# A change to a kernel

A Trainium2 kernel in raw Bass. Each change is traced through the code before it is run; then its result is given, and at the end why.

## The inputs

From the reference program:

~~~python
kernel_name = 'mk_macaron_d1_jaxref_r8_386d3d'
_drawn_inputs = setup_inputs
def setup_inputs(seed: int=0):
    np.random.seed(seed)
    _w = jnp.asarray
    def _L0_attn_setup():
        import jax, jax.numpy as jnp
        import numpy as np
        HEADS = 16
        DIM_HEADS = 64
        NUM_BUCKETS = 32
        MAX_DISTANCE = 128
        def _relative_position_bucket(rel_pos, num_buckets=NUM_BUCKETS, max_distance=MAX_DISTANCE):
            n = jnp.maximum(-rel_pos, 0)
            max_exact = num_buckets // 2
            is_small = n < max_exact
            nf = jnp.maximum(n, 1).astype(jnp.float32)
            val_if_large = max_exact + (jnp.log(nf / max_exact) / np.log(max_distance / max_exact) * (num_buckets - max_exact)).astype(jnp.int32)
            val_if_large = jnp.minimum(val_if_large, num_buckets - 1)
            return jnp.where(is_small, n, val_if_large)
        key = jax.random.key(seed)
        ks = jax.random.split(key, 6)
        B, N, D = (2, 256, 128)
        inner = HEADS * DIM_HEADS
        x = jax.random.normal(ks[0], (B, N, D), dtype=jnp.float32)
        Wq = jax.random.normal(ks[1], (D, inner), dtype=jnp.float32) * 0.02
        Wkv = jax.random.normal(ks[2], (D, 2 * DIM_HEADS), dtype=jnp.float32) * 0.02
        Wout = jax.random.normal(ks[3], (inner, D), dtype=jnp.float32) * 0.02
        bout = jnp.zeros((D,), dtype=jnp.float32)
        rel_emb = jax.random.normal(ks[4], (NUM_BUCKETS, HEADS), dtype=jnp.float32) * 0.02
        return {'x': x, 'Wq': Wq, 'Wkv': Wkv, 'Wout': Wout, 'bout': bout, 'rel_emb': rel_emb}
    _L0_attn_in = _L0_attn_setup()
    def _L0_ffn_setup():
        import jax, jax.numpy as jnp
        import numpy as np
        E = 8
        K = 2
        D = 128
        key = jax.random.key(seed)
        k0, k1, k2, k3 = jax.random.split(key, 4)
        x = jax.random.normal(k0, (2, 256, D), dtype=jnp.float32)
        gate_w = jax.random.normal(k1, (D, E), dtype=jnp.float32) * 0.02
        fc_w = jax.random.normal(k2, (E, D, 4 * D), dtype=jnp.float32) * 0.02
        proj_w = jax.random.normal(k3, (E, 4 * D, D), dtype=jnp.float32) * 0.02
        return {'x': x, 'gate_w': gate_w, 'fc_w': fc_w, 'proj_w': proj_w}
    _L0_ffn_in = _L0_ffn_setup()
    _d = {'L0_attn_x': _L0_attn_in['x'], 'L0_attn_Wq': _L0_attn_in['Wq'], 'L0_attn_Wkv': _L0_attn_in['Wkv'], 'L0_attn_Wout': _L0_attn_in['Wout'], 'L0_attn_bout': _L0_attn_in['bout'], 'L0_attn_rel_emb': _L0_attn_in['rel_emb'], 'L0_ffn_gate_w': _L0_ffn_in['gate_w'], 'L0_ffn_fc_w': _L0_ffn_in['fc_w'], 'L0_ffn_proj_w': _L0_ffn_in['proj_w']}
    _x0 = _d['L0_attn_x']
    _d['L0_attn_x'] = jax.random.normal(jax.random.fold_in(jax.random.key(seed), 1), (8, 512, 128), dtype=_x0.dtype)
    del _x0
    return _d
def setup_inputs(seed=0):
    import zlib
    import numpy as np
    out = dict(_drawn_inputs(seed))
    spreads = {'L0_attn_bout': (0.0, 0.1)}
    factors = {'L0_attn_Wq': 8.0, 'L0_attn_Wkv': 3.43, 'L0_attn_Wout': 3.478, 'L0_attn_rel_emb': 8.0}
    for name, (base, spread) in spreads.items():
        noise = np.random.default_rng([zlib.crc32(name.encode()), seed]).standard_normal(out[name].shape)
        drawn = base * np.exp(spread * noise) if base else spread * noise
        out[name] = jnp.asarray(drawn.astype(out[name].dtype))
    for name, factor in factors.items():
        out[name] = (out[name] * factor).astype(out[name].dtype)
    return out
~~~

## The kernel

This version passes the check below. Parts that the changes do not touch are left out, as marked.

~~~python
from contextlib import ExitStack
import math
import numpy as np
import concourse.bass as bass
from concourse import mybir
P = 128
D = 128
BATCH, SEQ = 8, 512
TILES = BATCH * SEQ // P
E, TOPK, F = 8, 2, 512
FC = F // P
ETILES = TILES * TOPK + E
PAIRS = TILES * TOPK
H, DH = 16, 64
HG, NG = 4, 4
QT = SEQ // P
BUCKETS, MAX_DISTANCE = 32, 128
RING = 3
EPS = 1e-5
MASKED = -3.0e38
LAG_AV = 2.0
LAG_Y = 0.9
LAG_R = 0.6
LEAD = 7.0
TAIL = 2.0
U_FIX = 0.0
S_FIX = 1.1
K_AT = -0.7
K_GAP = 1.4
Q_AT = -2.1
Q0_AT = 2.0
Q_GAP = 1.1
XT_AT = 1.1
LN_AT = 6.4
V_AT = -2.1
LATER = {("S", "act"): 0.6, ("T", "dve"): 1.15, ("T", "act"): 0.5, ("Y", "dve"): 0.3, ("S", "dve"): 0.1,
# ... lines 37 to 43 left out
ALU = mybir.AluOpType
ACT = mybir.ActivationFunctionType
AX = mybir.AxisListType.X
ds = bass.ds
def bucket(n):
    exact = BUCKETS // 2
    if n < exact:
        return n
    large = exact + int(math.log(n / exact) / math.log(MAX_DISTANCE / exact) * (BUCKETS - exact))
    return min(large, BUCKETS - 1)
def bucket_runs():
    runs = []
    for n in range(SEQ):
        if runs and runs[-1][0] == bucket(n):
            runs[-1][2] = n + 1
        else:
            runs.append([bucket(n), n, n + 1])
    return runs
def build(nc, x, Wq, Wkv, Wout, bout, rel_emb, gate_w, fc_w, proj_w, out):
    ctx = ExitStack()
    with ctx:
        def sb(name, shape, dt=F32):
            return ctx.enter_context(nc.sbuf_tensor(name, shape, dt))
        def sem(name):
            return ctx.enter_context(nc.semaphore(name))
        xn_dram = [nc.dram_tensor(f"xn_dram{r}", [TILES * P, D], F32).ap() for r in range(2)]
        y2_dram = [nc.dram_tensor(f"y2_dram{r}", [TILES * P * TOPK, D], F32).ap() for r in range(2)]
        ROW = SEQ + P
        bias_dram = nc.dram_tensor("bias_dram", [H, P, ROW], F32).ap()
        x_sb = sb("x_sb", [P, TILES, D])
        ident = sb("ident", [P, P])
        ones_bf = sb("ones_bf", [P, P], BF16)
        before = sb("before", [P, P], BF16)
# ... lines 77 to 79 left out
        rev8 = sb("rev8", [P, E])
        tile_start = sb("tile_start", [P, ETILES])
        gate_sb = sb("gate_sb", [P, E])
        w1_sb = sb("w1_sb", [P, E, F])
        w2_sb = sb("w2_sb", [P, E, FC, D])
        wqs = sb("wqs", [P, 2, H * DH], F32R)
# ... lines 86 to 99 left out
        with ffn:
            def fb(name, shape, dt=F32):
                return ffn.enter_context(nc.sbuf_tensor(name, shape, dt))
            yo = fb("yo", [P, 4, D])
            xngT = fb("xngT", [P, 2, 4 * P])
            lg = fb("lg", [P, TILES, E])
# ... lines 106 to 119 left out
            posf = fb("posf", [P, 2, PAIRS])
            tilef = fb("tilef", [P, PAIRS])
            in_tile = fb("in_tile", [P, PAIRS, P], BF16)
            which = fb("which", [P, PAIRS, 2, ETILES], BF16)
            inv = fb("inv", [P, 2, ETILES])
            invt = fb("invt", [P, 2, ETILES])
            sidx = fb("sidx", [P, ETILES], I32)
            gidx = fb("gidx", [P, ETILES], I32)
            etf = fb("etf", [P, ETILES])
            etile = fb("etile", [P, ETILES], I32)
            wtmp = fb("wtmp", [P, 2, TILES])
            xr = fb("xr", [P, 4, D])
            xrT = fb("xrT", [P, 2, P])
            hg = fb("hg", [P, 2, F])
            ecmp = hg[:].rearrange("p a f -> p (a f)")[:, 0:ETILES * E].rearrange("p (t e) -> p t e", e=E)
            hT = fb("hT", [P, 2, F])
            xn = in_tile[:].bitcast(F32).rearrange("p a b -> p (a b)").rearrange("p (t d) -> p t d", d=D)
            yc = in_tile[:].bitcast(F32).rearrange("p a b -> p (a b)").rearrange(
                "p (u q d) -> p u q d", u=4, q=4)
            rawq = which[:, 0:28, :, :].bitcast(F32).rearrange("p a b c -> p (a b c)")[:, 0:H * DH]
            rawkv = xr[:, 0, :]
            embT = fb("embT", [H, BUCKETS])
            brow = hg[0:H, :, :].rearrange("p a f -> p (a f)")[:, 0:SEQ + P]
        att = ExitStack()
        with att:
            def ab(name, shape, dt=F32):
                return att.enter_context(nc.sbuf_tensor(name, shape, dt))
            xa = ab("xa", [P, QT, D])
# ... lines 148 to 159 left out
        bank = [ctx.enter_context(nc.psum_tensor(f"bank{i}", [P, 512], F32)) for i in range(8)]
# ... lines 161 to 174 left out
        lg_diff, lg_exp, hot_done, prefix_ps, onehot_done, inv_ps, route_done = (
            sem(n) for n in ("lg_diff", "lg_exp", "hot_done", "prefix_ps", "onehot_done", "inv_ps", "route_done"))
        xrT_ps, xrT_done, up_ps, gelu_done, hT_ps, hT_done, y_ps, yo_done = (
            sem(n) for n in ("xrT_ps", "xrT_done", "up_ps", "gelu_done", "hT_ps", "hT_done", "y_ps", "yo_done"))
        y2_in = [sem(f"y2_in{i}") for i in range(4)]
        out_done = sem("out_done")
        comb1, combined = sem("comb1"), sem("combined")
        weights_done, pool_comb, pool_combined = sem("weights_done"), sem("pool_comb"), sem("pool_combined")
        xa_done, misc_ps, misc_hi, misc_free, proj_ps, proj_done, s_ps, s_done, exp_done, rsum_done, norm_done = (
            sem(n) for n in ("xa_done", "misc_ps", "misc_hi", "misc_free", "proj_ps", "proj_done", "s_ps", "s_done", "exp_done",
                             "rsum_done", "norm_done"))
        pt_ps, ph_done, pl_done, av_ps, bout_done, ot_done = (
            sem(n) for n in ("pt_ps", "ph_done", "pl_done", "av_ps", "bout_done", "ot_done"))
        block = ctx.enter_context(nc.Block())
        LAST = ETILES + 6
        def landed(r, k):
            return (r * ETILES // 4 + k // 4 + 1) * 16
        carriers = {}
        def apart(eng):
            eng.reg_alu(carriers[eng], carriers[eng], 1, op=ALU.bitwise_and)
        def carrier(eng):
            carriers[eng] = eng.alloc_register("carrier")
            eng.reg_mov(carriers[eng], 1)
        def carried(eng):
            eng.wait_ge(const_done, carriers[eng])
        def on(k, lag):
            return 0 <= k - lag < ETILES
        def attention_plan():
            span = [U_FIX + t + 1 for t in range(QT)]
            group = sum(span)
            start = [n // QT * group + sum(span[:n % QT]) for n in range(NG * QT)]
            period = NG * group + TAIL
            plan = [(V_AT, ("V", 0))]
            for n, at in enumerate(start):
                t = n % QT
                for jj in range(t + 1):
                    when = at + jj * span[t] / (t + 1)
                    plan.append((when, ("T", n, jj)))
                    plan.append((when + LAG_AV, ("AV", n, jj)))
                plan.append((when + LAG_AV + 0.01, ("O", n)))
                plan.append((when + LAG_AV + LAG_Y, ("Y", n)))
            def lead(at, task):
                plan.append((at + period, (task[0], 1) + task[2:]) if at < 0 else (at, task))
            lead(2 * group - LEAD + LN_AT - period, ("LN", 0))
            lead(3 * group - LEAD + XT_AT - period, ("xT", 0))
            for g in range(NG):
                for c in range(2):
                    at = g * group - LEAD + Q_AT + Q_GAP * c if g else 3 * group - LEAD + Q0_AT + Q_GAP * c - period
                    lead(at, ("Q", 0, g, c))
            lead(-LEAD + K_AT, ("K", 0))
            weight = [S_FIX + (t + 1) for t in range(QT)]
            for g in range(NG):
                a, z = g * group - LEAD + (K_GAP if g == 0 else 0), (g + 1) * group - LEAD
                for t in range(QT):
                    for h in range(HG):
                        done = sum(weight[:t]) + weight[t] * (h + 0.5) / HG
                        lead(a + (z - a) * done / sum(weight), ("S", 0, g * QT + t, h))
                    lead(a + (z - a) * sum(weight[:t + 1]) / sum(weight) + LAG_R, ("R", 0, g * QT + t))
            return sorted(plan, key=lambda x: x[0])
        def prologue_plan(plan):
            ahead = [x for _, x in plan if x[0] in AHEAD and x[1] == 1]
            return [(float(i), (x[0], 0) + x[2:]) for i, x in enumerate(ahead)]
        AHEAD = ("LN", "xT", "K", "Q", "S", "R")
        PLAN = attention_plan()
        FIRST = prologue_plan(PLAN)
        FINAL = [x for x in PLAN if not (x[1][0] in AHEAD and x[1][1] == 1)]
        USERS = ("xT", "K", "V", "Q")
        HIGHS = {"xT": 1, "K": 1, "V": 1, "Q": 2}
        def tally(plan):
            m = hi = 0
            out = []
            for _, x in plan:
                out.append((m, hi))
                if x[0] in USERS:
                    m, hi = m + 1, hi + HIGHS[x[0]]
            return out, m, hi
        TALLY, NM, NHI = tally(PLAN)
        _, PRE, PREHI = tally(FIRST)
        NS = NG * QT * HG
        NU = NG * QT
        NB = NG * QT * (QT + 1) // 2
        def walk(plan, b, engine):
            counts, _, _ = tally(plan)
            order = sorted(range(len(plan)), key=lambda i: plan[i][0] + LATER.get((plan[i][1][0], engine), 0.0))
            for i in order:
                m, hi = counts[i]
                yield plan[i][1], (m if plan is FIRST else b * NM + (PRE + m)), (hi if plan is FIRST else b * NHI + (PREHI + hi))
        def place_of(plan, b, task):
            m = tally(plan)[0][[x for _, x in plan].index(task)][0] + 1
            return m if plan is FIRST else b * NM + (PRE + m)
        FRONTS = 3
        FRONT_BANK = [bank[0], bank[1], bank[7]]
        PT_BANK = [bank[2], bank[3], bank[4]]
        OT_BANK = [bank[5], bank[6]]
        def fronts(plan):
            return [x for _, x in plan if x[0] in USERS + ("S",)]
        assert len(fronts(PLAN)) % FRONTS == 0
        assert all(x[:2] == ("S", 1) for x in fronts(PLAN)[-FRONTS:])
        def front_bank(plan, task):
            turn = fronts(plan).index(task)
            return FRONT_BANK[(turn - len(fronts(plan)) if plan is FIRST else turn) % FRONTS]
        def front_free(plan, b, task):
            turn = fronts(plan).index(task) - FRONTS
            if turn < 0 and plan is FIRST:
                return None
            kind, nb, *rest = fronts(plan)[turn] if turn >= 0 else ("S", 0, *fronts(PLAN)[turn][2:])
            if kind == "S":
                return s_done, (b + nb) * NS + (HG * rest[0] + rest[1] + 1)
            return misc_free, place_of(plan, b, (kind, nb, *rest))
        def attention(eng, run):
            run(FIRST, 0)
            with eng.Fori(0, BATCH - 1) as b:
                run(PLAN, b)
            run(FINAL, BATCH - 1)
        def blk(n, jj):
            g, t = divmod(n, QT)
            return g * (QT * (QT + 1) // 2) + t * (t + 1) // 2 + jj
        @block.sync
        def _(sp):
# ... lines 294 to 296 left out
            for i in range(1, 4):
                sp.dma_start(x_sb[:, 8 * i:8 * i + 8, :], xt[:, 8 * i:8 * i + 8, :]).then_inc(x_in[i], 16)
            sp.dma_start(w1_sb[:], fc_w.rearrange("e d f -> d e f")).then_inc(w1_in, 16)
            sp.dma_start(w2_sb[:], proj_w.rearrange("e (c p) d -> p e c d", p=P)).then_inc(w2_in, 16)
            def bias_sp():
                sp.wait_ge(brow_done, 1)
                sp.dma_start(bias_dram, brow.unsqueeze(1).to_broadcast([H, P, ROW])).then_inc(brow_out, 16)
                sp.wait_ge(brow_out, 16)
                src = bass.AP(tensor=bias_dram.tensor, offset=bias_dram.offset + P - 1,
                              ap=[[ROW - 1, P], [P * ROW, H], [1, SEQ]])
                sp.dma_start(bias_tab[:], src).then_inc(bias_in, 16)
            def ffn_sp(r):
                xd = xn_dram[r].rearrange("(t p) d -> p t d", p=P)
                with sp.Fori(0, TILES // 8) as i:
                    sp.wait_ge(xn_done, i * 8 + (r * TILES + 8))
                    sp.dma_start(xd[:, ds(i * 8, 8), :], xn[:, ds(i * 8, 8), :]).then_inc(xn_out, 16)
                if r == 0:
                    bias_sp()
                for s in range(4):
                    sp.wait_ge(scattered[s], 4 * ETILES * (r + 1))
                yd = y2_dram[r].rearrange("(t p k) d -> p t (k d)", p=P, k=TOPK)
                for gi in range(4):
# ... lines 319 to 336 left out
        def _(gp):
            g = nc.gpsimd
            g.memset(ident[:], 0.0).then_inc(const_done, 1)
            g.memset(before[:], 1.0).then_inc(const_done, 1)
            g.memset(ones_bf[:], 1.0).then_inc(const_done, 1)
            gp.wait_ge(const_done, 3)
            g.affine_select(out=ident[:], in_=ident[:], compare_op=ALU.not_equal, fill=1.0,
                            base=0, pattern=[[-1, P]], channel_multiplier=1).then_inc(const_done, 1)
            g.affine_select(out=before[:], in_=before[:], compare_op=ALU.is_gt, fill=0.0,
# ... lines 346 to 350 left out
            g.iota(rev8[:], pattern=[[-1, E]], base=E, channel_multiplier=0, **iota).then_inc(const_done, 1)
            g.iota(tile_start[:], pattern=[[P, ETILES]], base=0, channel_multiplier=0, **iota).then_inc(const_done, 1)
            g.memset(eps_t[:], EPS).then_inc(const_done, 1)
            g.memset(scan[:, :, 0:17, :], 0.0).then_inc(const_done, 1)
# ... lines 355 to 368 left out
            def ffn_pool(r):
                k0 = r * ETILES
                if r:
                    gp.wait_ge(proj_done, BATCH * NU)
                    g.memset(scan[:, :, 0:17, :], 0.0).then_inc(const_done, 1)
                    g.memset(escan[:, :, 0:5], 0.0).then_inc(const_done, 1)
                for c in range(TOPK):
                    own = slice(c * TILES, (c + 1) * TILES)
                    gp.wait_ge(tiles_done, TOPK * r + c + 1)
                    g.tensor_tensor(out=which[:, own, 1, :], in0=which[:, own, 0, :],
                                    in1=tile_val[:, own].unsqueeze(2).to_broadcast([P, TILES, ETILES]),
                                    op=ALU.mult).then_inc(pool_onehot, 1)
                gp.wait_ge(xn_out, 64 * (r + 1))
                gp.wait_ge(route_done, r + 1)
                for k in range(LAST):
                    if on(k, 0):
                        if k >= 4:
                            gp.wait_ge(xrT_ps, k0 + k - 3)
                        g.indirect_dma_start(out=xr[:, k % 4, :], out_offset=None, in_=xn_dram[r],
                                             in_offset=bass.IndirectOffsetOnAxis(ap=gidx[:, k:k + 1], axis=0),
                                             ).then_inc(gathered[k % 4], 16)
                    if on(k, 6):
                        n = k - 6
                        gp.wait_ge(yo_done, k0 + n + 1)
                        g.indirect_dma_start(out=y2_dram[r], in_=yo[:, n % 4, :], in_offset=None,
                                             out_offset=bass.IndirectOffsetOnAxis(ap=sidx[:, n:n + 1], axis=0),
                                             bounds_check=TILES * P * TOPK - 1, oob_is_err=False).then_inc(scattered[n % 4], 16)
                gp.wait_ge(weights_done, r + 1)
                for i in range(TILES // 16):
                    own = slice(i * 16 + 12, i * 16 + 16)
                    gp.wait_ge(y2_in[3], (i + r * (TILES // 16) + 1) * 16)
                    for c, w in ((0, gw1), (1, gw2)):
                        part = yc[:, 3, :, c * D:(c + 1) * D]
                        g.tensor_tensor(out=part, in0=part, in1=w[:, own].unsqueeze(2).to_broadcast([P, 4, D]),
                                        op=ALU.mult).then_inc(pool_comb, 1)
# ... lines 404 to 408 left out
            def attention_pool(plan, b):
                for task, _, _ in walk(plan, b, "pool"):
                    if task[0] == "LN":
                        gp.wait_ge(xa_done, (b + (task[1] + 1)) * QT)
                        xb = x_sb[:, ds((b + task[1]) * QT, QT), :]
                        g.tensor_tensor(out=xb, in0=xb, in1=bout_sb[:].unsqueeze(1).to_broadcast([P, QT, D]),
                                        op=ALU.add).then_inc(bout_done, 1)
# ... lines 416 to 424 left out
        def _(act):
            a = nc.scalar
            def ln_act(r):
                act.wait_ge(const_done, 13)
                act.wait_ge(ln_var, r + 1)
                a.activation(lnt[:, 3, :], lnt[:, 2, :], ACT.Ln, bias=eps_t[:, 0:1]).then_inc(ln_ln, 1)
                act.wait_ge(ln_ln, 2 * r + 1)
                a.activation(lnt[:, 4, :], lnt[:, 3, :], ACT.Exp, scale=-0.5).then_inc(ln_ln, 1)
            def ffn_act(r):
                ln_act(2 * r)
                with act.Fori(0, TILES // 8) as i:
                    for u in range(2):
                        act.wait_ge(xnT_ps, r * (TILES // 4) + i * 2 + (u + 1))
                        a.activation(xngT[:, u, :], bank[u][:], ACT.Copy).then_inc(xnT_sb, 1)
                if r == 0:
                    act.wait_ge(wa_in, 96)
                    a.activation(wqs[:, 0, :], rawq, ACT.Copy).then_inc(split_hi, 1)
                    a.activation(wks[:, 0, 0:DH], rawkv[:, 0:DH], ACT.Copy).then_inc(split_hi, 1)
                    a.activation(wks[:, 0, DH:P], rawkv[:, 0:DH], ACT.Copy).then_inc(split_hi, 1)
                    a.activation(wvs[:, 0, :], rawkv[:, DH:P], ACT.Copy).then_inc(split_hi, 1)
                act.wait_ge(lg_diff, r + 1)
                a.activation(wtmp[:, 1, :], wtmp[:, 0, :], ACT.Exp).then_inc(lg_exp, 1)
                k0 = r * ETILES
                for k in range(LAST):
                    if on(k, 2):
                        n = k - 2
                        act.wait_ge(xrT_ps, k0 + n + 1)
                        if n >= 2:
                            act.wait_ge(up_ps, k0 + n - 1)
                        a.activation(xrT[:, n % 2, :], bank[n % 2][:, 0:P], ACT.Copy).then_inc(xrT_done, 1)
                    if on(k, 3):
                        n = k - 3
                        act.wait_ge(up_ps, k0 + n + 1)
                        if n >= 2:
                            act.wait_ge(hT_ps, k0 + n - 1)
                        a.activation(hg[:, n % 2, :], bank[2 + n % 2][:], ACT.Gelu).then_inc(gelu_done, 1)
            def attention_act(plan, b):
                for task, m, hi in walk(plan, b, "act"):
                    kind = task[0]
                    if kind in USERS:
                        front = front_bank(plan, task)
                    if kind in ("xT", "K", "V"):
                        act.wait_ge(misc_ps, m + 1)
                        dst = {"xT": xTh[:], "K": kst[:, 0, :], "V": vst[:, :, 0:DH]}[kind]
                        src = front[:, 0:QT * DH].rearrange("p (t d) -> p t d", d=DH) if kind == "V" else front[:]
                        a.activation(dst, src, ACT.Copy).then_inc(misc_hi, 1)
                    elif kind == "Q":
                        _, _, g, c = task
                        act.wait_ge(misc_ps, m + 1)
                        for o in range(2):
                            a.activation(qst[0:DH, g % 2, 2 * c + o, :], front[DH * o:DH * o + DH, :], ACT.Copy,
                                         scale=DH ** -0.5).then_inc(misc_hi, 1)
                    elif kind == "S":
                        _, nb, n, h = task
                        w = (n % QT + 1) * P
                        act.wait_ge(s_done, (b + nb) * NS + (HG * n + h + 1))
                        a.activation(prob[n % QT][:, h, :], prob[n % QT][:, h, :], ACT.Exp, scale=-1.0,
                                     bias=negmax[:, (HG * n + h) % 8:(HG * n + h) % 8 + 1],
                                     accum_out=lsum[:, n % 4, h:h + 1]).then_inc(exp_done, 1)
                    elif kind == "T":
                        _, n, jj = task
                        i = blk(n, jj)
                        act.wait_ge(pt_ps, b * NB + (i + 1))
                        if i >= RING:
                            act.wait_ge(av_ps, b * NB + (i - RING + 1))
                        a.activation(ph[:, i % RING, :], PT_BANK[i % 3][:], ACT.Copy).then_inc(ph_done, 1)
                    elif kind == "O":
                        n = task[1]
                        act.wait_ge(av_ps, b * NB + (blk(n, n % QT) + 1))
                        if n >= 2:
                            act.wait_ge(proj_ps, b * NU + (n - 1))
                        a.activation(ot[:, n % 2, :], OT_BANK[n % 2][:], ACT.Copy).then_inc(ot_done, 1)
            ffn_act(0)
            ln_act(1)
            attention(act, attention_act)
            ffn_act(1)
        @block.vector
        def _(dve):
            v = nc.vector
            carrier(dve)
            def step_done(ins):
                vstep[0] += 1
                ins.then_inc(dstep, 1)
                dve.wait_ge(dstep, vstep[0])
            def async_done(ins):
                vstep[0] += 1
                ins.then_inc(dstep, 1)
            def waited():
                dve.wait_ge(dstep, vstep[0])
            def tile_stats(t):
                v.bn_stats(out=stats[:, ds(t, 1), :].rearrange("p a s -> p (a s)"),
                           in_=x_sb[:, ds(t, 1), :].rearrange("p a d -> p (a d)")).then_inc(dstep, 1)
            def layer_norm_stats(r):
                if r < 2:
# ... lines 519 to 541 left out
            def bias_row():
                dve.wait_ge(wa_in, 96)
                async_done(v.memset(brow[:, SEQ:], MASKED))
                for k, n0, n1 in bucket_runs():
                    async_done(v.tensor_scalar(brow[:, SEQ - n1:SEQ - n0], embT[:, k:k + 1].to_broadcast([H, n1 - n0]),
                                               DH ** 0.5, None, ALU.mult))
                waited()
                v.engine_nop().then_inc(brow_done, 1)
            def routing(r):
# ... lines 551 to 607 left out
                for own in choices:
                    v.tensor_tensor(which[:, own, 0, :], tile_start[:].unsqueeze(1).to_broadcast([P, TILES, ETILES]),
                                    tilef[:, own].unsqueeze(2).to_broadcast([P, TILES, ETILES]),
                                    ALU.is_equal).then_inc(tiles_done, 1)
                for c, own in enumerate(choices):
# ... lines 613 to 618 left out
                if r == 0:
                    dve.wait_ge(brow_out, 16)
                step_done(v.tensor_tensor(ecmp, tile_start[:].unsqueeze(2).to_broadcast([P, ETILES, E]),
                                          ends[:].unsqueeze(1).to_broadcast([P, ETILES, E]), ALU.is_ge))
                step_done(v.tensor_reduce(out=etf[:], in_=ecmp[:, :, 0:E - 1], op=ALU.add, axis=AX))
                async_done(v.tensor_copy(etile[:], etf[:]))
                dve.wait_ge(lg_exp, r + 1)
                step_done(v.tensor_scalar(wtmp[:, 0, :], wtmp[:, 1, :], 2.0, 2.0, ALU.mult, ALU.add))
# ... lines 627 to 629 left out
                dve.wait_ge(inv_ps, r + 1)
                step_done(v.tensor_copy(inv[:].rearrange("p a b -> p (a b)"), bank[5][:, 0:2 * ETILES]))
                step_done(v.scalar_tensor_tensor(out=invt[:, 0, :], in0=inv[:, 1, :], scalar=2.0 * P, in1=inv[:, 0, :],
                                                 op0=ALU.mult, op1=ALU.add))
# ... lines 634 to 641 left out
            def ffn_dve(r):
                layer_norm_stats(2 * r)
                if r == 0:
                    dve.wait_ge(const_done, 13)
                with dve.Fori(0, TILES // 8) as i:
                    for u in range(8):
                        t = i * 8 + u
                        v.tensor_scalar(xn[:, ds(t, 1), :].rearrange("p a d -> p (a d)"),
                                        x_sb[:, ds(t, 1), :].rearrange("p a d -> p (a d)"),
                                        mean[:, ds(t, 1)], rstd[:, ds(t, 1)], ALU.subtract, ALU.mult).then_inc(xn_done, 1)
                if r == 0:
                    bias_row()
                routing(r)
                k0 = r * ETILES
                for k in range(LAST):
                    if on(k, 4):
                        n = k - 4
                        dve.wait_ge(hT_ps, k0 + n + 1)
                        if n >= 2:
                            dve.wait_ge(y_ps, k0 + n - 1)
                        v.tensor_copy(hT[:, n % 2, :], bank[4 + n % 2][:]).then_inc(hT_done, 1)
                    if on(k, 5):
                        n = k - 5
                        dve.wait_ge(y_ps, k0 + n + 1)
                        if n >= 4:
                            dve.wait_ge(scattered[n % 4], landed(r, n - 4))
                        v.tensor_copy(yo[:, n % 4, :], bank[6 + n % 2][:, 0:D]).then_inc(yo_done, 1)
                with dve.Fori(0, TILES // 16) as i:
                    for u in range(3):
                        dve.wait_ge(y2_in[u], (i + (r * (TILES // 16) + 1)) * 16)
                        for c, w in ((0, gw1), (1, gw2)):
                            for q in range(4):
                                t = i * 16 + (u * 4 + q)
                                xt = x_sb[:, ds(t, 1), :].rearrange("p a d -> p (a d)")
                                v.scalar_tensor_tensor(out=xt, in0=yc[:, u, q, c * D:(c + 1) * D], scalar=w[:, ds(t, 1)],
                                                       in1=xt, op0=ALU.mult, op1=ALU.add).then_inc(comb1 if c == 0 else combined, 1)
                            if c == 0:
                                dve.wait_ge(comb1, i * 12 + (r * (TILES * 3 // 4) + (u + 1) * 4))
            def attention_dve(plan, b):
                project_and_score(plan, b)
                if plan is not FIRST:
                    dve.wait_ge(proj_done, (b + 1) * NU)
                    for q in range(QT):
                        tile_stats(b * QT + q)
            def project_and_score(plan, b):
                for task, m, hi in walk(plan, b, "dve"):
# ... lines 688 to 690 left out
                    if kind == "LN":
                        for q in range(QT):
                            t = (b + task[1]) * QT + q
                            v.tensor_scalar(xa[:, q, :], x_sb[:, ds(t, 1), :].rearrange("p a d -> p (a d)"),
                                            mean[:, ds(t, 1)], rstd[:, ds(t, 1)], ALU.subtract, ALU.mult).then_inc(xa_done, 1)
                    elif kind in ("xT", "K", "V"):
                        dve.wait_ge(misc_hi, hi + 1)
# ... lines 698 to 701 left out
                    elif kind == "Q":
                        _, _, g, c = task
                        for o in range(2):
                            dve.wait_ge(misc_hi, hi + (o + 1))
                            ins = v.scalar_tensor_tensor(out=qst[DH:P, g % 2, 2 * c + o, :], in0=front[DH * o:DH * o + DH, :],
                                                         scalar=DH ** -0.5, in1=qst[0:DH, g % 2, 2 * c + o, :].bitcast(F32),
                                                         op0=ALU.mult, op1=ALU.subtract)
                        ins.then_inc(misc_free, 1)
                    elif kind == "Y":
                        n = task[1]
# ... lines 712 to 714 left out
                        else:
                            dve.wait_ge(proj_done, b * NU + (n - QT + 1))
                        xt = x_sb[:, ds(b * QT + n % QT, 1), :].rearrange("p a d -> p (a d)")
                        v.tensor_tensor(xt, xt, OT_BANK[n % 2][:, 0:D], ALU.add).then_inc(proj_done, 1)
                    elif kind == "S":
# ... lines 720 to 746 left out
            attention(dve, attention_dve)
            dve.wait_ge(proj_done, BATCH * NU)
            ffn_dve(1)
        @block.tensor
        def _(pe):
            t_ = nc.tensor
            pe.wait_ge(const_done, 13)
            pe.wait_ge(small_in, 16)
            def three(dst, hi, lo, mh, ml, first=True, last=True):
                t_.matmul(dst, hi, mh, start=first, stop=False)
                t_.matmul(dst, hi, ml, start=False, stop=False)
                return t_.matmul(dst, lo, mh, start=False, stop=last)
            expert = [pe.alloc_register(f"expert{i}") for i in range(4)]
            def expert_of(s):
                return pe.snap(expert[s % 4], min_val=0, max_val=E - 1)
            def ffn_pe(r):
                g0 = r * (TILES // 4)
                def transposes(gi, u):
                    pe.wait_ge(xn_done, r * TILES + gi * 4 + 4)
                    for q in range(4):
                        ins = t_.transpose(bank[u][:, q * P:(q + 1) * P], xn[:, gi * 4 + q, :], ident[:])
                    ins.then_inc(xnT_ps, 1)
                def logits(gi, u):
                    pe.wait_ge(xnT_sb, g0 + gi + 1)
                    for q in range(4):
                        t_.matmul(bank[2][:, (gi * 4 + q) * E:(gi * 4 + q + 1) * E], xngT[:, u, q * P:(q + 1) * P], gate_sb[:],
                                  start=True, stop=True).then_inc(logit_ps, 1)
                groups = TILES // 4
# ... lines 775 to 780 left out
                hot = ohb[:].rearrange("p t e -> p (t e)")
                t_.matmul(bank[3][:, 0:TILES * E], ones_bf[:], hot, start=True, stop=True)
                t_.matmul(bank[4][:, 0:TILES * E], before[:], hot, start=True, stop=True).then_inc(prefix_ps, 1)
                for c in range(PAIRS):
                    if c % TILES == 0:
                        pe.wait_ge(onehot_done, TOPK * r + c // TILES + 1)
                    ins = t_.matmul(bank[5][:, 0:2 * ETILES], in_tile[:, c, :], which[:, c, :, :].rearrange("p a b -> p (a b)"),
                                    start=(c == 0), stop=(c == PAIRS - 1))
                ins.then_inc(inv_ps, 1)
                pe.wait_ge(route_done, r + 1)
                if r == 0:
                    pe.wait_ge(w1_in, 16)
                    pe.wait_ge(w2_in, 16)
                k0 = r * ETILES
                for k in range(LAST):
                    if on(k, 2):
                        n = k - 2
                        pe.reg_load(expert[n % 4], etile[0:1, n:n + 1])
                        pe.wait_ge(gathered[n % 4], landed(r, n))
                        if n >= 2:
                            pe.wait_ge(xrT_done, k0 + n - 1)
                        t_.transpose(bank[n % 2][:, 0:P], xr[:, n % 4, :], ident[:]).then_inc(xrT_ps, 1)
                    if on(k, 3):
                        n = k - 3
                        e = expert_of(n)
                        pe.wait_ge(xrT_done, k0 + n + 1)
                        if n >= 2:
                            pe.wait_ge(gelu_done, k0 + n - 1)
                        t_.matmul(bank[2 + n % 2][:], xrT[:, n % 2, :], w1_sb[:, ds(e, 1), :].rearrange("p a f -> p (a f)"),
                                  start=True, stop=True).then_inc(up_ps, 1)
                    if on(k, 4):
                        n = k - 4
                        pe.wait_ge(gelu_done, k0 + n + 1)
                        if n >= 2:
                            pe.wait_ge(hT_done, k0 + n - 1)
                        for c in range(FC):
                            ins = t_.transpose(bank[4 + n % 2][:, c * P:(c + 1) * P], hg[:, n % 2, c * P:(c + 1) * P], ident[:])
                        ins.then_inc(hT_ps, 1)
                    if on(k, 5):
                        n = k - 5
                        e = expert_of(n)
                        pe.wait_ge(hT_done, k0 + n + 1)
                        if n >= 2:
                            pe.wait_ge(yo_done, k0 + n - 1)
                        for c in range(FC):
                            ins = t_.matmul(bank[6 + n % 2][:, 0:D], hT[:, n % 2, c * P:(c + 1) * P],
                                            w2_sb[:, ds(e, 1), c, :].rearrange("p a d -> p (a d)"),
                                            start=(c == 0), stop=(c == FC - 1))
                        ins.then_inc(y_ps, 1)
            def attention_pe(plan, b):
                for task, m, _ in walk(plan, b, "pe"):
                    kind = task[0]
                    if kind == "xT":
                        pe.wait_ge(xa_done, (b + (task[1] + 1)) * QT)
                    if kind in USERS + ("S",):
                        front = front_bank(plan, task)
                        free = front_free(plan, b, task)
                        if free:
# ... lines 839 to 841 left out
                    if kind == "xT":
                        for q in range(QT):
                            ins = t_.transpose(front[:, q * P:(q + 1) * P], xa[:, q, :], ident[:])
                    elif kind == "K":
                        ins = three(front[:], wks[:, 0, :], wks[:, 1, :], xTh[:], xTl[:])
                    elif kind == "V":
                        for q in range(QT):
                            c = slice(q * P, (q + 1) * P)
                            ins = three(front[:, q * DH:(q + 1) * DH], xTh[:, c], xTl[:, c], wvs[:, 0, :], wvs[:, 1, :])
                    elif kind == "Q":
                        _, _, g, c = task
                        c = slice((2 * g + c) * P, (2 * g + c + 1) * P)
                        ins = three(front[:], wqs[:, 0, c], wqs[:, 1, c], xTh[:], xTl[:])
                    elif kind == "Y":
                        n = task[1]
                        pe.wait_ge(ot_done, b * NU + (n + 1))
                        for h in range(HG):
                            ins = t_.matmul(OT_BANK[n % 2][:, 0:D], ot[:, n % 2, h * P:(h + 1) * P], wo_sb[:, HG * (n // QT) + h, :],
                                            start=(h == 0), stop=(h == HG - 1))
                        ins.then_inc(proj_ps, 1)
                    if kind in USERS:
                        ins.then_inc(misc_ps, 1)
                    elif kind == "S":
                        _, nb, n, h = task
# ... lines 866 to 872 left out
                        q = qst[:, g % 2, h, t * P:(t + 1) * P]
                        t_.matmul(front[:, 0:w], q, kst[:, 0, 0:w], start=True, stop=False)
                        t_.matmul(front[:, 0:w], q, kst[:, 1, 0:w], start=False, stop=True).then_inc(s_ps, 1)
                    elif kind == "T":
                        _, n, jj = task
# ... lines 878 to 882 left out
                        for h in range(HG):
                            ins = t_.transpose(PT_BANK[i % 3][:, h * P:(h + 1) * P], prob[n % QT][:, h, jj * P:(jj + 1) * P], ident[:])
                        ins.then_inc(pt_ps, 1)
                    elif kind == "AV":
                        _, n, jj = task
# ... lines 888 to 894 left out
                        pe.wait_ge(pl_done, b * NB + (i + 1))
                        t_.matmul(OT_BANK[n % 2][:], vst[:, jj, :], pl[:, i % RING, :], start=False, stop=(jj == n % QT)).then_inc(av_ps, 1)
            ffn_pe(0)
            pe.wait_ge(wa_in, 96)
            attention(pe, attention_pe)
            ffn_pe(1)
_INS = ["L0_attn_x", "L0_attn_Wq", "L0_attn_Wkv", "L0_attn_Wout", "L0_attn_bout", "L0_attn_rel_emb",
        "L0_ffn_gate_w", "L0_ffn_fc_w", "L0_ffn_proj_w"]
def kernel(**inputs):
# ... lines 904 to 907 left out
    for name in _INS:
        a = np.ascontiguousarray(inputs[name])
        arrays[name] = a
        args.append(nc.dram_tensor(name, a.shape, mybir.dt.from_np(a.dtype), kind="ExternalInput").ap())
    args.append(nc.dram_tensor("out", (BATCH, SEQ, D), F32, kind="ExternalOutput").ap())
# ... lines 913 to 916 left out
~~~

## The check

Each version is built for the chip and then run in the instruction-level simulator with its race detector on. The run must end, and the outputs must be finite and agree with the reference within bounds. A version can fail by a data race, a semaphore race, a deadlock, NaN or inf, wrong values, a read of memory that it has not written, or a refusal by the build. The simulator fills memory that was never written with NaN and refuses most reads of bytes that still belong to an earlier tile.

## Change 1, to the kernel above

~~~diff
--- before.py
+++ after.py
@@ -129,10 +129,10 @@
             etile = fb("etile", [P, ETILES], I32)
             wtmp = fb("wtmp", [P, 2, TILES])
             xr = fb("xr", [P, 4, D])
-            xrT = fb("xrT", [P, 2, P])
-            hg = fb("hg", [P, 2, F])
+            xrT = fb("xrT", [P, 3, P])
+            hg = fb("hg", [P, 3, F])
             ecmp = hg[:].rearrange("p a f -> p (a f)")[:, 0:ETILES * E].rearrange("p (t e) -> p t e", e=E)
-            hT = fb("hT", [P, 2, F])
+            hT = fb("hT", [P, 3, F])
             xn = in_tile[:].bitcast(F32).rearrange("p a b -> p (a b)").rearrange("p (t d) -> p t d", d=D)
             yc = in_tile[:].bitcast(F32).rearrange("p a b -> p (a b)").rearrange(
                 "p (u q d) -> p u q d", u=4, q=4)
@@ -186,7 +186,7 @@
         pt_ps, ph_done, pl_done, av_ps, bout_done, ot_done = (
             sem(n) for n in ("pt_ps", "ph_done", "pl_done", "av_ps", "bout_done", "ot_done"))
         block = ctx.enter_context(nc.Block())
-        LAST = ETILES + 6
+        LAST = ETILES + 10
         def landed(r, k):
             return (r * ETILES // 4 + k // 4 + 1) * 16
         carriers = {}
@@ -197,6 +197,7 @@
             eng.reg_mov(carriers[eng], 1)
         def carried(eng):
             eng.wait_ge(const_done, carriers[eng])
+        XR_BANK, UP_BANK, HT_BANK, Y_BANK = bank[0:2], bank[2:4], bank[4:6], bank[6:8]
         def on(k, lag):
             return 0 <= k - lag < ETILES
         def attention_plan():
@@ -387,8 +388,8 @@
                         g.indirect_dma_start(out=xr[:, k % 4, :], out_offset=None, in_=xn_dram[r],
                                              in_offset=bass.IndirectOffsetOnAxis(ap=gidx[:, k:k + 1], axis=0),
                                              ).then_inc(gathered[k % 4], 16)
-                    if on(k, 6):
-                        n = k - 6
+                    if on(k, 10):
+                        n = k - 10
                         gp.wait_ge(yo_done, k0 + n + 1)
                         g.indirect_dma_start(out=y2_dram[r], in_=yo[:, n % 4, :], in_offset=None,
                                              out_offset=bass.IndirectOffsetOnAxis(ap=sidx[:, n:n + 1], axis=0),
@@ -449,15 +450,15 @@
                     if on(k, 2):
                         n = k - 2
                         act.wait_ge(xrT_ps, k0 + n + 1)
-                        if n >= 2:
-                            act.wait_ge(up_ps, k0 + n - 1)
-                        a.activation(xrT[:, n % 2, :], bank[n % 2][:, 0:P], ACT.Copy).then_inc(xrT_done, 1)
-                    if on(k, 3):
-                        n = k - 3
+                        if n >= 3:
+                            act.wait_ge(up_ps, k0 + n - 2)
+                        a.activation(xrT[:, n % 3, :], XR_BANK[n % 2][:, 0:P], ACT.Copy).then_inc(xrT_done, 1)
+                    if on(k, 4):
+                        n = k - 4
                         act.wait_ge(up_ps, k0 + n + 1)
-                        if n >= 2:
-                            act.wait_ge(hT_ps, k0 + n - 1)
-                        a.activation(hg[:, n % 2, :], bank[2 + n % 2][:], ACT.Gelu).then_inc(gelu_done, 1)
+                        if n >= 3:
+                            act.wait_ge(hT_ps, k0 + n - 2)
+                        a.activation(hg[:, n % 3, :], UP_BANK[n % 2][:], ACT.Gelu).then_inc(gelu_done, 1)
             def attention_act(plan, b):
                 for task, m, hi in walk(plan, b, "act"):
                     kind = task[0]
@@ -654,18 +655,18 @@
                 routing(r)
                 k0 = r * ETILES
                 for k in range(LAST):
-                    if on(k, 4):
-                        n = k - 4
+                    if on(k, 6):
+                        n = k - 6
                         dve.wait_ge(hT_ps, k0 + n + 1)
-                        if n >= 2:
-                            dve.wait_ge(y_ps, k0 + n - 1)
-                        v.tensor_copy(hT[:, n % 2, :], bank[4 + n % 2][:]).then_inc(hT_done, 1)
-                    if on(k, 5):
-                        n = k - 5
+                        if n >= 3:
+                            dve.wait_ge(y_ps, k0 + n - 2)
+                        v.tensor_copy(hT[:, n % 3, :], HT_BANK[n % 2][:]).then_inc(hT_done, 1)
+                    if on(k, 8):
+                        n = k - 8
                         dve.wait_ge(y_ps, k0 + n + 1)
                         if n >= 4:
                             dve.wait_ge(scattered[n % 4], landed(r, n - 4))
-                        v.tensor_copy(yo[:, n % 4, :], bank[6 + n % 2][:, 0:D]).then_inc(yo_done, 1)
+                        v.tensor_copy(yo[:, n % 4, :], Y_BANK[n % 2][:, 0:D]).then_inc(yo_done, 1)
                 with dve.Fori(0, TILES // 16) as i:
                     for u in range(3):
                         dve.wait_ge(y2_in[u], (i + (r * (TILES // 16) + 1)) * 16)
@@ -756,9 +757,9 @@
                 t_.matmul(dst, hi, mh, start=first, stop=False)
                 t_.matmul(dst, hi, ml, start=False, stop=False)
                 return t_.matmul(dst, lo, mh, start=False, stop=last)
-            expert = [pe.alloc_register(f"expert{i}") for i in range(4)]
+            expert = [pe.alloc_register(f"expert{i}") for i in range(8)]
             def expert_of(s):
-                return pe.snap(expert[s % 4], min_val=0, max_val=E - 1)
+                return pe.snap(expert[s % 8], min_val=0, max_val=E - 1)
             def ffn_pe(r):
                 g0 = r * (TILES // 4)
                 def transposes(gi, u):
@@ -795,35 +796,35 @@
                 for k in range(LAST):
                     if on(k, 2):
                         n = k - 2
-                        pe.reg_load(expert[n % 4], etile[0:1, n:n + 1])
+                        pe.reg_load(expert[n % 8], etile[0:1, n:n + 1])
                         pe.wait_ge(gathered[n % 4], landed(r, n))
                         if n >= 2:
                             pe.wait_ge(xrT_done, k0 + n - 1)
-                        t_.transpose(bank[n % 2][:, 0:P], xr[:, n % 4, :], ident[:]).then_inc(xrT_ps, 1)
-                    if on(k, 3):
-                        n = k - 3
+                        t_.transpose(XR_BANK[n % 2][:, 0:P], xr[:, n % 4, :], ident[:]).then_inc(xrT_ps, 1)
+                    if on(k, 4):
+                        n = k - 4
                         e = expert_of(n)
                         pe.wait_ge(xrT_done, k0 + n + 1)
                         if n >= 2:
                             pe.wait_ge(gelu_done, k0 + n - 1)
-                        t_.matmul(bank[2 + n % 2][:], xrT[:, n % 2, :], w1_sb[:, ds(e, 1), :].rearrange("p a f -> p (a f)"),
+                        t_.matmul(UP_BANK[n % 2][:], xrT[:, n % 3, :], w1_sb[:, ds(e, 1), :].rearrange("p a f -> p (a f)"),
                                   start=True, stop=True).then_inc(up_ps, 1)
-                    if on(k, 4):
-                        n = k - 4
+                    if on(k, 6):
+                        n = k - 6
                         pe.wait_ge(gelu_done, k0 + n + 1)
                         if n >= 2:
                             pe.wait_ge(hT_done, k0 + n - 1)
                         for c in range(FC):
-                            ins = t_.transpose(bank[4 + n % 2][:, c * P:(c + 1) * P], hg[:, n % 2, c * P:(c + 1) * P], ident[:])
+                            ins = t_.transpose(HT_BANK[n % 2][:, c * P:(c + 1) * P], hg[:, n % 3, c * P:(c + 1) * P], ident[:])
                         ins.then_inc(hT_ps, 1)
-                    if on(k, 5):
-                        n = k - 5
+                    if on(k, 8):
+                        n = k - 8
                         e = expert_of(n)
                         pe.wait_ge(hT_done, k0 + n + 1)
                         if n >= 2:
                             pe.wait_ge(yo_done, k0 + n - 1)
                         for c in range(FC):
-                            ins = t_.matmul(bank[6 + n % 2][:, 0:D], hT[:, n % 2, c * P:(c + 1) * P],
+                            ins = t_.matmul(Y_BANK[n % 2][:, 0:D], hT[:, n % 3, c * P:(c + 1) * P],
                                             w2_sb[:, ds(e, 1), c, :].rearrange("p a d -> p (a d)"),
                                             start=(c == 0), stop=(c == FC - 1))
                         ins.then_inc(y_ps, 1)
~~~

### Trace

**Step 1. The diff, hunk by hunk.**
- SBUF: `xrT`, `hg`, `hT` go from 2 to 3 slots. `ecmp` and `brow` are views of `hg`.
- `LAST` goes from `ETILES + 6` to `ETILES + 10`. It bounds the expert loops of Pool, ACT, DVE and PE.
- `XR_BANK, UP_BANK, HT_BANK, Y_BANK` are list slices over banks 0-1, 2-3, 4-5, 6-7.
- Pool: the scatter lag goes from 6 to 10.
- ACT: the `xrT` copy stays at lag 2 with slot n%3 and waits `up_ps` at n-2. Gelu moves to lag 4 with slot n%3 and waits `hT_ps` at n-2.
- DVE: the `hT` copy moves to lag 6 with slot n%3 and waits `y_ps` at n-2. The `yo` copy moves to lag 8.
- PE: expert registers go from 4 to 8. Lags become transpose 2, up 4, hT 6, y 8; the SBUF reads of `xrT`, `hg` and `hT` use n%3 and banks stay n%2.

**Step 2. Sizes and loop ends.** TILES = 8·512/128 = 32 and ETILES = 64+8 = 72, so LAST = 82. The deepest stage is `on(k, 10)`, whose last n is 71 at k = 81, the final trip. The y stage ends at k = 79. Every stage therefore runs 72 times, and each counter still grows by 72 per pass, as `k0 = r * ETILES` needs. SP's `scattered[s], 4 * ETILES * (r + 1)` asks 288 per pass, which is 18 scatters × 16, and 72/4 = 18. No count is lost.

**Step 3. Do the SBUF slots of three get overwritten early?**
- `xrT`: ACT copy n=3 writes slot 0 after `up_ps >= k0+1`, so up 0, its last reader, is complete. n=40 writes slot 1 after `up_ps >= k0+38`, which covers up 37, also slot 1. n=71 waits 69, covering up 68; 71%3 = 68%3 = 2.
- `hg`: gelu n=3 waits `hT_ps >= k0+1`. That increment sits on the fourth transpose of tile 0. The Trainium skill's tensor-engine page says matmuls complete in program order, so the increment on the last one covers all four.
- `hT`: copy n=3 waits `y_ps >= k0+1`, carried by the last of the four accumulating matmuls, so the slot's reads are finished.
- Tiles n = 0, 1, 2 need no guard against each other, since they occupy different slots.

The readers use n%3 as well: `xrT[:, n % 3, :]`, `hg[:, n % 3, ...]`, `hT[:, n % 3, ...]`. Each reader waits the producer's count n+1.

**Step 4. Three SBUF slots but two PSUM banks: were the bank guards loosened too?** They were left at distance two.
- Transpose n into `XR_BANK[n % 2]` waits `xrT_done >= k0+n-1`, so copy n-2 has drained the bank.
- Up n waits `gelu_done >= k0+n-1`, hence gelu n-2 is done.
- hT n waits `hT_done` at n-1, and y n waits `yo_done` at n-1, each covering n-2.

For n=5: the transpose writes bank 1 after copy 3. Consumers of n read only after `xrT_ps`, `up_ps`, `hT_ps` or `y_ps` reaches n+1, and PE cannot write that bank again until n+2, which waits for that consumer. No two engines meet in one bank.

**Step 5. First use of each bank after routing.** Bank 5 held the inverse table, which DVE copies after `inv_ps`. Banks 3 and 4 held the prefix results. PE waits `route_done >= r + 1` before the expert loop. The placement of that increment is in a left-out part of `routing`, but PE's wait before the loop is unmoved, and later lags only push UP, HT and Y writes further behind it. Banks 0 and 1 keep their old lag of 2. This closes as far as the print shows.

**Step 6. Do the longer lags form a cycle?** At trip k:
- PE: transpose k-2 needs gather k-2 (Pool trip k-2) and copy k-4 (ACT trip k-2). Up k-4 needs copy k-4 and gelu k-6, both ACT trips k-2. But copy k-4 belongs to trip k-2 and gelu k-6 likewise, so both are earlier. hT k-6 needs gelu k-6 (ACT k-2) and copy k-8 (DVE k-2). y k-8 needs hT copy k-8 (DVE k-2) and yo k-10 (DVE k-2).
- ACT: copy k-2 needs transpose k-2 (PE k) and up k-5 (PE k-1). Gelu k-4 needs up k-4 (PE k) and hT k-7 (PE k-1).
- DVE: hT copy k-6 needs hT k-6 (PE k) and y k-9 (PE k-1). yo k-8 needs y k-8 (PE k) and scatter k-12 (Pool k-2).
- Pool: gather k needs transpose k-4 (PE k-2). Scatter k-10 needs yo k-10 (DVE k-2).

Every edge goes to an earlier trip, or from ACT/DVE to PE of the same trip, and PE never depends on its own trip elsewhere. No cycle exists.

**Step 7. `yo` with four slots and a scatter ten behind.** yo n=4 (DVE trip 12) writes slot 0 after `scattered[0] >= landed(0, 0)` = 16. Scatter 0 is issued at Pool trip 10, behind gather 10, which needs transpose 6 at PE trip 8. That precedes trip 12. For n=71, landed(0,67) = 17·16 = 272, the 17th scatter on slot 3. Could scatter 71 contribute to that wait? It follows `yo_done >= 72`, which follows this wait, so only one scatter per semaphore is in flight and the full multiple of 16 is unambiguous. In pass 1, landed adds 18 to the count, consistent.

**Step 8. `xr` and the gathers.** Unmoved: gather k=4 waits `xrT_ps >= k0+1`, so transpose 0 has read slot 0. `gathered[n % 4]` is met only by gather n, since gather n+4 follows transpose n.

**Step 9. Expert registers.** `reg_load(expert[n % 8])` runs at trip n+2; reads occur at trips n+4 and n+8. The reload by n+8 runs at trip n+10. With n=0: loaded at 2, read at 4 and 8, reloaded at 10. Four registers would have been reloaded at trip 6, before the y read; eight suffice. `expert_of` takes `s % 8` and snaps after each load, at every use. Whether the PE has four more registers is not stated by the Trainium skill; the number of `snap` calls is unchanged.

**Step 10. Views and space.** `ecmp` takes 576 of 1536 floats and `brow` 640, both within `hg`. The first gelu follows `up_ps`, itself behind `route_done`; in pass 0 DVE waits `brow_out` before writing `ecmp`, so the bias DMA has read `brow`. Slot 2 is first read after gelu 2 writes it. Growth is 512+2048+2048 = 4608 bytes per partition; the total cannot be formed because allocations are left out.

The `with ffn:` scope closes before `att` opens, so shifted addresses alias attention buffers differently. DVE starts attention after its combine, which follows `y2_in` from the completed scatters; xT on PE waits `xa_done`, and ACT follows PE. For pass 1, DVE and Pool wait `proj_done, BATCH * NU`. Omitted allocations and waits could matter, but no printed access crosses this.

**Step 11. Weighing.** No printed line yields a fault. The riskiest new access is hT copy n into slot n%3 under the loosened guard, closed by `dve.wait_ge(y_ps, k0 + n - 2)`; next is the late expert read, closed by `expert[n % 8]`. Residual doubt lies in register supply and hidden allocations. The forecast is that the version passes.

Verdict before the run: it passes the check (chance of passing: 88 in 100).

### Result

The version passed the check.

## Why change 1 passed

A near version failed with a data race:

~~~text
PsumBankConflict: PSUM bank conflict (core 0): PE WRITE(bank0) and the earlier Activation READ(bank0) both use PSUM bank 0, partitions 0-31, and nothing orders them: the earlier instruction is Activation instruction #16 and engine PE is only synchronized with Activation instructions through #15.
Prior Instruction I-1534 : ACT Activation wait:S[xrT_ps]>=1 out=[dt.float32@xrT_set:[[384, 128], [1, 128]]] in=[dt.float32@bank0_set:[[512, 128], [1, 128]], 0, 1, 0] func=ActivationFunctionType.Copy  update:S[xrT_done]++1
[cut]
~~~

From that version to this one (the hunks that bear on the fault; 4 others are left out):

~~~diff
--- before.py
+++ after.py
@@ -198,8 +198,5 @@
         def carried(eng):
             eng.wait_ge(const_done, carriers[eng])
-        XR_SLOT = [bank[0][:, q * P:(q + 1) * P] for q in range(4)]
-        Y_SLOT = [bank[1][:, q * P:(q + 1) * P] for q in range(4)]
-        UP_BANK = [bank[2], bank[3], bank[4]]
-        HT_BANK = [bank[5], bank[6], bank[7]]
+        XR_BANK, UP_BANK, HT_BANK, Y_BANK = bank[0:2], bank[2:4], bank[4:6], bank[6:8]
         def on(k, lag):
             return 0 <= k - lag < ETILES
@@ -456,5 +453,5 @@
                         if n >= 3:
                             act.wait_ge(up_ps, k0 + n - 2)
-                        a.activation(xrT[:, n % 3, :], XR_SLOT[n % 4], ACT.Copy).then_inc(xrT_done, 1)
+                        a.activation(xrT[:, n % 3, :], XR_BANK[n % 2][:, 0:P], ACT.Copy).then_inc(xrT_done, 1)
                     if on(k, 4):
                         n = k - 4
@@ -802,22 +799,22 @@
                         pe.reg_load(expert[n % 8], etile[0:1, n:n + 1])
                         pe.wait_ge(gathered[n % 4], landed(r, n))
-                        if n >= 4:
-                            pe.wait_ge(xrT_done, k0 + n - 3)
-                        t_.transpose(XR_SLOT[n % 4], xr[:, n % 4, :], ident[:]).then_inc(xrT_ps, 1)
+                        if n >= 2:
+                            pe.wait_ge(xrT_done, k0 + n - 1)
+                        t_.transpose(XR_BANK[n % 2][:, 0:P], xr[:, n % 4, :], ident[:]).then_inc(xrT_ps, 1)
                     if on(k, 4):
                         n = k - 4
                         e = expert_of(n)
                         pe.wait_ge(xrT_done, k0 + n + 1)
-                        if n >= 3:
-                            pe.wait_ge(gelu_done, k0 + n - 2)
-                        t_.matmul(UP_BANK[n % 3][:], xrT[:, n % 3, :], w1_sb[:, ds(e, 1), :].rearrange("p a f -> p (a f)"),
+                        if n >= 2:
+                            pe.wait_ge(gelu_done, k0 + n - 1)
+                        t_.matmul(UP_BANK[n % 2][:], xrT[:, n % 3, :], w1_sb[:, ds(e, 1), :].rearrange("p a f -> p (a f)"),
                                   start=True, stop=True).then_inc(up_ps, 1)
                     if on(k, 6):
                         n = k - 6
                         pe.wait_ge(gelu_done, k0 + n + 1)
-                        if n >= 3:
-                            pe.wait_ge(hT_done, k0 + n - 2)
+                        if n >= 2:
+                            pe.wait_ge(hT_done, k0 + n - 1)
                         for c in range(FC):
-                            ins = t_.transpose(HT_BANK[n % 3][:, c * P:(c + 1) * P], hg[:, n % 3, c * P:(c + 1) * P], ident[:])
+                            ins = t_.transpose(HT_BANK[n % 2][:, c * P:(c + 1) * P], hg[:, n % 3, c * P:(c + 1) * P], ident[:])
                         ins.then_inc(hT_ps, 1)
                     if on(k, 8):
~~~

The easiest place to break was PSUM. The change raises the SBUF slots from two to three and loosens the SBUF guards to distance three, while each stage still alternates between two banks.

The PE guard must therefore stay at distance two. For the gathered tiles it does: `if n >= 2: pe.wait_ge(xrT_done, k0 + n - 1)` precedes the write to `XR_BANK[n % 2]`. Transposes 0 and 1 go to banks 0 and 1, and transpose 2 returns to bank 0 only after copy 0.

The near version put four tiles in one bank: `XR_SLOT = [bank[0][:, q * P:(q + 1) * P] for q in range(4)]`, guarded only by `if n >= 4`, `k0 + n - 3`. Its columns were disjoint, but the bank was shared. The message names the Activation read of bank0 that waits `S[xrT_ps]>=1`, so copy 0, and a PE write to bank0 that nothing orders after it. That write is transpose 1 or 2: PE issues both before its first wait on `xrT_done`, which belongs to up 0 at trip 4.

The rule is that two engines must not be in one bank and quadrant unordered, whatever the columns. The simulator enforces it, and the Trainium skill's PSUM page states it, with a hardware error and wrong data on the chip. The near version was not run on a chip.

The trace in hindsight. The forecast was right. Step 4 decided it: it asked whether the bank guards had been loosened along with the slots, and found transpose n waiting for copy n-2 before reusing `XR_BANK[n % 2]`, with the same distance in the other three stages. 

Step 5 rested on left-out lines of `routing`. Step 10 could not form the space total and left the attention aliasing open, and Step 9 left the register supply open. The pass settles, for the simulator and the build, that the eight registers and the 4608 added bytes fit and that the shifted addresses race nowhere.

To carry over. When SBUF slots and PSUM buffers of a pipeline are re-counted separately, check the PE's wait against the number of banks, not the number of slots or column ranges: tiles in disjoint columns of one bank still collide between two engines.
